# A change to a kernel

A Trainium2 kernel in raw Bass. Each change is traced through the code before it is run; then its result is given, and at the end why.

## The inputs

The reference program's inputs, by name, type and shape:

~~~text
x: float32 [6250, 96]
src: int32 [200000]
dst: int32 [200000]
edge_attr_17: float32 [200000, 17]
L0_gnn_W1: float32 [96, 17]
L0_gnn_b1: float32 [96]
L0_gnn_W2: float32 [96, 96]
L0_gnn_b2: float32 [96]
L0_gnn_Ws: float32 [96, 96]
L0_gnn_bs: float32 [96]
L0_gnn_Wn: float32 [96, 96]
L0_gnn_bn: float32 [96]
L1_gnn_W: float32 [96, 96]
L1_gnn_b: float32 [96]
~~~

## The kernel

This version passes the check below. Parts that the changes do not touch are left out, as marked.

~~~python
from contextlib import ExitStack
import concourse.bass as bass
from concourse import mybir
F32 = mybir.dt.float32
BF16 = mybir.dt.bfloat16
F16 = mybir.dt.float16
I32 = mybir.dt.int32
ALU = mybir.AluOpType
ACT = mybir.ActivationFunctionType
AX = mybir.AxisListType
P = 128
N = 6250
E = 200000
D = 96
DE = 17
D1 = D + 1
R = 3
PW = R * D1 + 1
TILES = -(-N // P)
LAST = N - (TILES - 1) * P
NPAD = TILES * P
Q = 7
TURNS = TILES // Q
J = 8
GE = J * P
GROUPS = -(-E // GE)
EPAD = GROUPS * GE
S = 4
STEPS = GROUPS // S
W = 96
WMAX = -(-NPAD // W)
HALF = 512
BP = 98
BQ = GROUPS // BP
EPS = 1e-5
PB = 10
KEYS = TILES * PB
SECTIONS = ((6, 1), (6, 2), (9, 3), (3, 4))
COUNTED = sum(turns for turns, _ in SECTIONS)
CG = COUNTED * S
MAXB = max(parts for _, parts in SECTIONS)
assert 2 * COUNTED + 1 == STEPS
assert GROUPS % S == 0 and TILES % Q == 0 and GROUPS % BP == 0
def after(it, wraps=0):
    return it + (2 + wraps)
def bank_start(bank):
    return S * sum(turns for turns, parts in SECTIONS if parts <= bank)
def gnn_program(nc, x, src_ids, src_cols, dst_ids, dst_flat, edge_attr, w1t, b1, w2t, b2, wst, bs, wnt, bn, w, b, out):
    table = [nc.dram_tensor("node_table0", (NPAD, D), F32, kind="Internal").ap(),
             nc.dram_tensor("node_table1", (NPAD, PW), BF16, kind="Internal").ap()]
    bounds_dram = nc.dram_tensor("bounds_dram", (3, GROUPS), I32, kind="Internal").ap()
    with ExitStack() as ctx:
        def sb(name, shape, dt=F32):
            return ctx.enter_context(nc.sbuf_tensor(name, shape, dt))
        def sem(name):
            return ctx.enter_context(nc.semaphore(name))
# ... lines 57 to 62 left out
        parts1 = parts1_rows[:, :, 0:R * D1].rearrange("p t (r d) -> p t r d", r=R)
        root = xc
        stat = sb("stat", [P, 4, TILES])
        acc = [sb(f"acc{n}", [D1, NPAD + W]) for n in range(2)]
        rel = sb("rel", [P, GROUPS, J])
        base_i = sb("base_i", [P, GROUPS], I32)
        base_f = sb("base_f", [P, GROUPS])
        bnd = sb("bnd", [BP, 3, BQ], I32)
        bounds = sb("bounds", [1, 3 * GROUPS], I32)
        dst_i = xc[:, :, :].rearrange("p t d -> p (t d)")[:, 0:GROUPS * J].bitcast(I32)
        dst_b = parts1_rows[0:BP, :, :].rearrange("p t d -> p (t d)")[:, 0:2 * BQ * GE].bitcast(I32)\
            .rearrange("p (q e) -> p q e", e=GE)
        iota = sb("iota", [P, W])
        ident = sb("ident", [P, P])
        idx = [sb(f"idx{s}", [P, J], I32) for s in range(S)]
        gat1 = [sb(f"gat{s}", [P, J, PW], BF16) for s in range(S)]
        gat0 = [t[:, :, :].rearrange("p j d -> p (j d)")[:, 0:2 * J * D].bitcast(F32).rearrange("p (j d) -> p j d", d=D)
                for t in gat1]
        arena = sb("arena", [P, S * GE + GE + 2 * J * D])
# ... lines 82 to 86 left out
        onehot = [sb(f"onehot{u}", [P, J, W], BF16) for u in range(2)]
        x_rel = sb("x_rel", [P, J])
        x_onehot = sb("x_onehot", [P, J, W], BF16)
# ... lines 90 to 94 left out
        iota16 = sb("iota16", [P, MAXB * P], F16)
        num_now = [sb(f"num_now{u}", [P, 2, J]) for u in range(2)]
        bad = sb("bad", [1, 8], I32)
        wide_f = sb("wide_f", [1, 8])
        bounds_f = sb("bounds_f", [1, CG])
        arena16 = arena[:, :].bitcast(F16)
        xc_flat = xc[:, :, :].rearrange("p t d -> p (t d)")
        key_hot = [arena16[:, u * J * KEYS:(u + 1) * J * KEYS].rearrange("p (j k) -> p j k", k=KEYS) for u in range(2)]
        low_hot = [arena16[:, 2 * J * KEYS:2 * J * KEYS + J * MAXB * P].rearrange("p (j k) -> p j k", k=MAXB * P),
                   xc_flat[:, 2 * CG * J:2 * CG * J + J * MAXB * P // 2].bitcast(F16).rearrange("p (j k) -> p j k", k=MAXB * P)]
        numbers = xc_flat[:, 0:2 * CG * J].rearrange("p (g c j) -> p g c j", c=2, j=J)
        work = [xc_flat[:, (2 + k) * CG * J:(3 + k) * CG * J].rearrange("p (g j) -> p g j", j=J) for k in range(4)]
        src_i = parts0[0][:, :, :, :].rearrange("p j r d -> p (j r d)")[:, 0:2 * CG * J].bitcast(I32)\
            .rearrange("p (g j) -> p g j", j=J)
        h16 = h_sb[:, :, :].rearrange("p t d -> p (t d)").bitcast(F16)
        def counts(parts):
            return h16[:, 0:TILES * S * parts * PB].rearrange("p (t s n) -> p t s n", s=S, n=parts * PB)
# ... lines 112 to 117 left out
        hid_ps = ctx.enter_context(nc.psum_tensor("hid_ps", [P, 2 * HALF], F32))
        w_ps = ctx.enter_context(nc.psum_tensor("w_ps", [P, J, P], F32))
        agg_ps = [ctx.enter_context(nc.psum_tensor(f"agg_ps{u}", [P, HALF], F32)) for u in range(2)]
        node_ps = ctx.enter_context(nc.psum_tensor("node_ps", [P, J, P], F32))
        at_ps = w_ps
        w_flat = w_ps[:, :, :].rearrange("p j n -> p (j n)")
        count_ps = [bank[:, half * HALF:half * HALF + KEYS] for bank in (hid_ps[:, :], w_flat) for half in range(2)]
        applied_ps = node_ps[:, :, :].rearrange("p j n -> p (j n)")[:, HALF:2 * HALF]
# ... lines 126 to 133 left out
        base_in = sem("base_in")
# ... lines 135 to 144 left out
        idx_in = slots("idx_in")
# ... lines 146 to 155 left out
        onehot_done = slots("onehot_done")
        agg_done = slots("agg_done")
        added = slots("added")
# ... lines 159 to 162 left out
        bad_ready = sem("bad_ready")
        src_in = sem("src_in")
        num_copied = sem("num_copied")
        hot_ready = sem("hot_ready")
        hot_used = sem("hot_used")
        counted = [sem(f"counted{k}") for k in range(MAXB)]
        count_copied = [sem(f"count_copied{k}") for k in range(MAXB)]
        applied = sem("applied")
        count_added = sem("count_added")
# ... lines 172 to 181 left out
        def nodes(t):
            return t.rearrange("(t p) d -> p t d", p=P)
        @block.sync
        def _(sp):
            sp.dma_start(dst_b, dst_flat.rearrange("(p q e) -> p q e", p=BP, e=GE)).then_inc(dstb_in, 16)
            sp.wait_ge(x_zeroed, 1)
            sp.dma_start(x_sb[:, 0:TILES - 1, :], nodes(x[0:(TILES - 1) * P, :])).then_inc(x_in, 16)
            sp.dma_start(x_sb[0:LAST, TILES - 1, :], x[(TILES - 1) * P:N, :]).then_inc(x_in, 16)
            sp.dma_start(dst_i, dst_ids).then_inc(dst_in, 16)
            for tile, array in ((w1t_sb[:, :], w1t), (b1_sb[:, :], b1), (w2t_sb[0:D, :], w2t), (w2t_sb[D:D1, :], b2),
                                (wst_sb[0:D, :], wst), (wst_sb[D:D1, :], bs), (wnt_sb[0:D, :], wnt),
                                (wnt_sb[D:D1, :], bn), (w_sb[0:D, 0:D], w), (w_sb[D:D1, 0:D], b)):
                sp.dma_start(tile, array).then_inc(weights_in, 16)
            for group in (*hid_done, *relu_done, w_done, msg_done, part1_done, rest_done, part2_done, part3_done,
                          onehot_done, agg_done, added):
                for slot in group:
                    sp.sem_inc(slot, 1)
            for start in (*count_copied, applied, count_added, hot_used, hot_used):
                sp.sem_inc(start, 1)
            sp.wait_ge(bounds_ready, 1)
            sp.dma_start(bounds_dram.rearrange("c (p q) -> p c q", p=BP), bnd[:, :, :]).then_inc(bounds_out, 16)
            sp.wait_ge(bounds_out, 16)
            sp.dma_start(bounds[:, :], bounds_dram.rearrange("c g -> (c g)").rearrange("(a n) -> a n", a=1)).then_inc(bounds_in, 16)
            sp.dma_start(base_i[:, :], bounds_dram[0:1, :].to_broadcast([P, GROUPS])).then_inc(base_in, 16)
            sp.wait_ge(h_ready, 1)
            sp.dma_start(nodes(table[0]), h_sb[:, :, 0:D]).then_inc(table_out, 16)
            with sp.Fori(0, STEPS) as it:
                for s in range(S):
                    g = it * S + s
                    sp.wait_ge(hid_done[1][s], after(it, -1))
                    sp.dma_start(ea[s][:, :], edge_attr[bass.ds(g, 1), :, :].rearrange("g c e -> (g c) e")).then_inc(ea_in[s], 16)
                    sp.wait_ge(msg_done[s], after(it, -1))
                    sp.dma_start(idx[s][:, :], src_ids[bass.ds(g, 1), :, :].rearrange("g p j -> (g p) j")).then_inc(idx_in[s], 16)
            for s in range(S):
                sp.wait_ge(agg_done[s], STEPS + 1)
            sp.dma_start(src_i, src_cols.rearrange("p (g j) -> p g j", j=J)).then_inc(src_in, 16)
            sp.wait_ge(table_ready, 1)
            sp.dma_start(nodes(table[1]), parts1_rows[:, :, :]).then_inc(table_out, 16)
            def second_ids(first):
                with sp.Fori(first, STEPS) as it:
                    for s in range(S):
                        g = it * S + s
                        sp.wait_ge(agg_done[s], after(it, STEPS - 1))
                        sp.dma_start(idx[s][:, :], src_ids[bass.ds(g, 1), :, :].rearrange("g p j -> (g p) j")).then_inc(idx_in[s], 16)
            sp.wait_ge(bad_ready, 1)
            wide = sp.value_load(bad[0:1, 0:1], min_val=0, max_val=8)
            with sp.If(wide > 0):
                second_ids(0)
            with sp.If(wide < 1):
                for s in range(S):
                    sp.sem_inc(idx_in[s], 16 * COUNTED)
                second_ids(COUNTED)
            for turn in range(TURNS):
                sp.wait_ge(out_ready, turn + 1)
                full = Q if turn < TURNS - 1 else Q - 1
                t0 = turn * Q
                sp.dma_start(nodes(out[t0 * P:(t0 + full) * P, :]), xc[:, t0:t0 + full, :]).then_inc(out_written, 16)
            sp.dma_start(out[(TILES - 1) * P:N, :], xc[0:LAST, TILES - 1, :]).then_inc(out_written, 16)
            sp.wait_ge(out_written, 16 * (TURNS + 1))
        @block.gpsimd
        def _(pool):
            pool.iota(iota[:, :], [[1, W]], base=0, channel_multiplier=0,
                      allow_small_or_imprecise_dtypes=True).then_inc(pool_consts, 1)
            pool.iota(shifts[:, :], [[W, WMAX]], base=0, channel_multiplier=0,
                      allow_small_or_imprecise_dtypes=True).then_inc(pool_consts, 1)
            pool.memset(ident[:, :], 0.0).then_inc(pool_consts, 1)
            pool.wait_ge(pool_consts, 3)
            pool.affine_select(out=ident[:, :], in_=ident[:, :], compare_op=ALU.not_equal, fill=1.0, base=0,
                               pattern=[[-1, P]], channel_multiplier=1).then_inc(pool_consts, 1)
            for n in range(2):
                pool.memset(acc[n][:, :], 0.0).then_inc(acc_ready, 1)
            pool.iota(iota16[:, :], [[1, MAXB * P]], base=0, channel_multiplier=0,
                      allow_small_or_imprecise_dtypes=True).then_inc(pool_consts, 1)
            def gathers(layer, gat, used, first):
                with pool.Fori(first, STEPS) as it:
                    for s in range(S):
                        pool.wait_ge(used[s], after(it, layer * STEPS - 1))
                        pool.nop(nofuse=True)
                        pool.wait_ge(idx_in[s], it * 16 + (16 * layer * STEPS + 16))
                        pool.nop(nofuse=True)
                        for j in range(J):
                            pool.indirect_dma_start(gat[s][:, j, :], None, table[layer],
                                                    bass.IndirectOffsetOnAxis(ap=idx[s][:, j:j + 1], axis=0)).then_inc(gat_in[layer][s], 16)
            pool.wait_ge(table_out, 16)
            gathers(0, gat0, msg_done, 0)
            pool.wait_ge(bad_ready, 1)
            wide = pool.value_load(bad[0:1, 0:1], min_val=0, max_val=8)
            pool.wait_ge(table_out, 32)
            with pool.If(wide > 0):
                gathers(1, gat1, agg_done, 0)
            with pool.If(wide < 1):
                gathers(1, gat1, agg_done, COUNTED)
        @block.scalar
        def _(act):
            def root_of(n):
                act.wait_ge(var_ready, n + 1)
                nc.scalar.activation(stat[:, 2, :], stat[:, 1, :], ACT.Sqrt).then_inc(std_ready, 1)
# ... lines 279 to 311 left out
            def sums(layer):
                act.wait_ge(added[S - 1], after(STEPS * (layer + 1) - 1))
                with act.Fori(0, TURNS) as it:
                    act.wait_ge(node_done, it + (TURNS * (layer + 1) + 1))
                    nc.scalar.activation(at, acc[layer][:, bass.ds(it * (Q * P), Q * P)].rearrange("p (q n) -> p q n", n=P),
                                         ACT.Copy).then_inc(copied, 1)
            sums(0)
            root_of(1)
# ... lines 320 to 325 left out
            with act.If(wide < 1):
                t0 = 0
                for turns, parts in SECTIONS:
                    with act.Fori(t0, t0 + turns) as t:
                        for s in range(S):
                            g = t * S + s
                            for k in range(parts):
                                act.wait_ge(counted[k], g + (1 - bank_start(k)))
                                if s == 0 and k == 0:
                                    act.wait_ge(applied, t + 1)
                                nc.scalar.activation(counts(parts)[:, :, s, k * PB:(k + 1) * PB],
                                                     count_ps[k].rearrange("p (t n) -> p t n", n=PB),
                                                     ACT.Copy).then_inc(count_copied[k], 1)
                    t0 += turns
            sums(1)
        @block.tensor
        def _(pe):
# ... lines 343 to 413 left out
            def gathered(it, s, turn):
                pe.wait_ge(gat_in[1][s], turn * (16 * J) + 16 * J)
                aggregate(it, s, it + STEPS, gat1[s][:, :, 0:R * D1].rearrange("p j (r d) -> p j r d", r=R), D1)
            def count(t, s, parts):
                g = t * S + s
                pe.wait_ge(hot_ready, g + 1)
                for k in range(parts):
                    pe.wait_ge(count_copied[k], g + (1 - bank_start(k)))
                    for j in range(J):
                        last = nc.tensor.matmul(count_ps[k], low_hot[s % 2][:, j, k * P:(k + 1) * P], key_hot[s % 2][:, j, :],
                                                start=(j == 0), stop=(j == J - 1))
                    last.then_inc(counted[k], 1)
                pe.sem_inc(hot_used, 1)
            def apply(t, parts):
                for k in range(parts):
                    pe.wait_ge(count_copied[k], t * S + (S + 1 - bank_start(k)))
                pe.wait_ge(count_added, t * S + 1)
                width = S * parts * PB
                for tile in range(TILES):
                    for r in range(R):
                        last = nc.tensor.matmul(applied_ps[0:D1, 0:width], parts1[:, tile, r, :],
                                                counts(parts)[:, tile, :, :].rearrange("p s n -> p (s n)"),
                                                start=(tile == 0 and r == 0), stop=(tile == TILES - 1 and r == R - 1))
                last.then_inc(applied, 1)
# ... lines 438 to 443 left out
            with pe.If(wide < 1):
                for s in range(S):
                    pe.sem_inc(agg_done[s], COUNTED)
                t0 = 0
                for turns, parts in SECTIONS:
                    with pe.Fori(t0, t0 + turns) as t:
                        for s in range(S):
                            count(t, s, parts)
                            gathered(t + COUNTED, s, t)
                        apply(t, parts)
                    t0 += turns
                for s in range(S):
                    gathered(STEPS - 1, s, COUNTED)
# ... lines 457 to 459 left out
        def _(dve):
            steps = [0]
            def step(ins):
                steps[0] += 1
                ins.then_inc(dve_step, 1)
                dve.wait_ge(dve_step, steps[0])
# ... lines 466 to 485 left out
            step(nc.vector.tensor_reduce(bnd[:, 0, :], dst_b, axis=AX.X, op=ALU.min))
            step(nc.vector.tensor_reduce(bnd[:, 1, :], dst_b, axis=AX.X, op=ALU.max))
            step(nc.vector.tensor_single_scalar(bnd[:, 1, :], bnd[:, 1, :], 1, ALU.add))
# ... lines 489 to 498 left out
            layernorm(0)
            dve.wait_ge(base_in, 16)
            step(nc.vector.tensor_copy(base_f[:, :], base_i[:, :]))
            step(nc.vector.tensor_tensor(rel[:, :, :], rel[:, :, :], base_f[:, :].unsqueeze(2).to_broadcast([P, GROUPS, J]), ALU.subtract))
# ... lines 503 to 509 left out
            step(nc.vector.tensor_tensor(bounds_f[:, :], bounds[:, GROUPS:GROUPS + CG], bounds[:, 0:CG], ALU.subtract))
            t0 = 0
            for n, (turns, parts) in enumerate(SECTIONS):
                step(nc.vector.tensor_reduce(wide_f[:, n:n + 1], bounds_f[:, t0 * S:(t0 + turns) * S], axis=AX.X, op=ALU.max))
                step(nc.vector.tensor_single_scalar(wide_f[:, n:n + 1], wide_f[:, n:n + 1], float(parts * PB), ALU.is_gt))
                t0 += turns
            step(nc.vector.reduce_sum(wide_f[:, 4:5], wide_f[:, 0:4], axis=AX.X))
            nc.vector.tensor_copy(bad[:, 0:1], wide_f[:, 4:5]).then_inc(bad_ready, 1)
# ... lines 518 to 525 left out
            def add_before(turn, s, layer, width):
                b = (s - 1) % S
                wraps = -1 if s == 0 else 0
                base = dve.snap(base_before, min_val=0, max_val=NPAD - 1)
                dve.wait_ge(agg_done[b], after(turn, wraps))
                dve.wait_ge(added[(s - 2) % S], after(turn, -1 if s < 2 else 0))
                to = acc[layer][0:width, bass.ds(base, W)]
                nc.vector.tensor_tensor(to, to, agg_ps[b % 2][0:width, 0:W], ALU.add).then_inc(added[b], 1)
# ... lines 534 to 569 left out
            def group1(it, s, first=False):
                g = it * S + s
                base = dve.value_load(bounds[0:1, bass.ds(g, 1)], min_val=0, max_val=NPAD - 1)
                compare(onehot[s % 2], rel[:, bass.ds(g, 1), :].rearrange("p g j -> p (g j)")).then_inc(onehot_done[s], 1)
                if not first:
                    add_before(it + STEPS, s, 1, D1)
                dve.reg_mov(base_before, base)
                further_windows(g, base, 1, D1)
# ... lines 578 to 596 left out
            def number():
                head = rel[:, 0:CG, :]
                dve.wait_ge(src_in, 16)
                high_i, low_i, part = work[0].bitcast(I32), work[1].bitcast(I32), work[2]
                step(nc.vector.tensor_single_scalar(high_i, src_i, 7, ALU.logical_shift_right))
                step(nc.vector.tensor_single_scalar(low_i, src_i, P - 1, ALU.bitwise_and))
                step(nc.vector.tensor_copy(numbers[:, :, 0, :], high_i))
                step(nc.vector.tensor_copy(numbers[:, :, 1, :], low_i))
                step(nc.vector.tensor_single_scalar(part, head, float(PB), ALU.is_ge))
                for k in range(2, MAXB):
                    step(nc.vector.scalar_tensor_tensor(part, head, float(k * PB), part, ALU.is_ge, ALU.add))
                step(nc.vector.scalar_tensor_tensor(numbers[:, :, 1, :], part, float(P), numbers[:, :, 1, :], ALU.mult, ALU.add))
                step(nc.vector.scalar_tensor_tensor(numbers[:, :, 0, :], numbers[:, :, 0, :], float(PB), head, ALU.mult, ALU.add))
                step(nc.vector.scalar_tensor_tensor(numbers[:, :, 0, :], part, float(-PB), numbers[:, :, 0, :], ALU.mult, ALU.add))
            def hot_rows(t, s, parts):
                g = t * S + s
                now = num_now[s % 2]
                nc.vector.tensor_copy(now[:, :, :], numbers[:, bass.ds(g, 1), :, :].rearrange("p g c j -> p (g c) j")).then_inc(num_copied, 1)
                dve.wait_ge(num_copied, g + 1)
                dve.wait_ge(hot_used, g + 1)
                for j in range(J):
                    nc.vector.tensor_scalar(key_hot[s % 2][:, j, :], iota16[:, 0:KEYS], now[:, 0, j:j + 1], None, ALU.is_equal)
                    last = nc.vector.tensor_scalar(low_hot[s % 2][:, j, 0:parts * P], iota16[:, 0:parts * P], now[:, 1, j:j + 1],
                                                   None, ALU.is_equal)
                last.then_inc(hot_ready, 1)
            def add_counted(t, it, parts):
                dve.wait_ge(applied, t + 1)
                dve.wait_ge(added[S - 1], after(it + STEPS, -1))
                for s in range(S):
                    base = dve.value_load(bounds[0:1, bass.ds(t * S + (s - S), 1)], min_val=0, max_val=NPAD - 1)
                    dve.wait_ge(count_added, t * S + (s - S + 1))
                    to = acc[1][:, bass.ds(base, parts * PB)]
                    nc.vector.tensor_tensor(to, to, applied_ps[0:D1, s * parts * PB:(s + 1) * parts * PB], ALU.add).then_inc(count_added, 1)
                dve.wait_ge(count_added, t * S + 1)
                dve.nop(nofuse=True)
            def both(t, parts, parts_before, first=False):
                for s in range(S):
                    hot_rows(t, s, parts)
                    if s == 1 and not first:
                        add_counted(t, t + COUNTED, parts_before)
                    group1(t + COUNTED, s, first=(first and s == 0))
# ... lines 638 to 645 left out
            with dve.If(wide < 1):
                for s in range(S):
                    dve.sem_inc(onehot_done[s], COUNTED)
                    dve.sem_inc(added[s], COUNTED)
                dve.wait_ge(table_ready, 1)
                number()
                t0 = 0
                before = None
                for turns, parts in SECTIONS:
                    both(t0, parts, before, first=(t0 == 0))
                    with dve.Fori(t0 + 1, t0 + turns) as t:
                        both(t, parts, parts)
                    t0 += turns
                    before = parts
                group1(STEPS - 1, 0)
                add_counted(COUNTED, STEPS - 1, before)
                for s in range(1, S):
                    group1(STEPS - 1, s)
            add_before(2 * STEPS, 0, 1, D1)
# ... lines 665 to 677 left out
def kernel(x, src, dst, edge_attr_17, L0_gnn_W1, L0_gnn_b1, L0_gnn_W2, L0_gnn_b2, L0_gnn_Ws, L0_gnn_bs,
# ... lines 679 to 682 left out
    def padded(a, fill):
        return np.concatenate([np.asarray(a), np.full((EPAD - E, *a.shape[1:]), fill, np.asarray(a).dtype)])
# ... lines 685 to 702 left out
    aps = [nc.dram_tensor(k, v.shape, mybir.dt.from_np(v.dtype), kind="ExternalInput").ap() for k, v in arrays.items()]
    out = nc.dram_tensor("out", (N, D), F32, kind="ExternalOutput").ap()
# ... lines 705 to 707 left out
~~~

## The check

Each version is built for the chip and then run in the instruction-level simulator with its race detector on. The run must end, and the outputs must be finite and agree with the reference within bounds. A version can fail by a data race, a semaphore race, a deadlock, NaN or inf, wrong values, a read of memory that it has not written, or a refusal by the build. The simulator fills memory that was never written with NaN and refuses most reads of bytes that still belong to an earlier tile.

## Change 1, to the kernel above

~~~diff
--- before.py
+++ after.py
@@ -33,22 +33,49 @@
 BP = 98
 BQ = GROUPS // BP
 EPS = 1e-5
-PB = 10
-KEYS = TILES * PB
-SECTIONS = ((6, 1), (6, 2), (9, 3), (3, 4))
-COUNTED = sum(turns for turns, _ in SECTIONS)
-CG = COUNTED * S
-MAXB = max(parts for _, parts in SECTIONS)
-assert 2 * COUNTED + 1 == STEPS
+BANKS = 4
+U = 2
+class Section:
+    def __init__(self, before, turns, groups, units, parts, nodes):
+        self.turns, self.groups, self.units, self.parts, self.nodes = turns, groups, units, parts, nodes
+        self.window = parts * nodes
+        self.keys = TILES * nodes
+        self.tiles = J // units
+        self.fills = groups * units * parts
+        self.adds = groups * units
+        self.turn0 = before.turn_end if before else 0
+        self.group0 = before.group_end if before else 0
+        self.fill0 = before.fill0 + before.turns * before.fills if before else 0
+        self.add0 = before.add0 + before.turns * before.adds if before else 0
+        self.turn_end = self.turn0 + turns
+        self.group_end = self.group0 + turns * groups
+    def group(self, t, c):
+        return t * self.groups + (self.group0 - self.turn0 * self.groups + c)
+    def fill(self, t, n):
+        return t * self.fills + (self.fill0 - self.turn0 * self.fills + n)
+    def add(self, t, n):
+        return t * self.adds + (self.add0 - self.turn0 * self.adds + n)
+def sections(*shapes):
+    made = []
+    for shape in shapes:
+        made.append(Section(made[-1] if made else None, *shape))
+    return made
+SECTIONS = sections((3, 8, 1, 1, 10), (3, 8, 2, 1, 10), (6, 6, 2, 2, 8), (5, 4, 2, 2, 10), (3, 4, 2, 3, 8))
+TURNS1 = SECTIONS[-1].turn_end
+CG = SECTIONS[-1].group_end
+SKIP = CG // S
+KEYS = max(x.keys for x in SECTIONS)
+LOWS = P * max(x.parts for x in SECTIONS)
+assert SKIP * S == CG and SKIP + TURNS1 == STEPS
+assert all(x.fills % BANKS == 0 and x.groups % 2 == 0 and x.keys <= HALF and x.adds * x.window <= HALF for x in SECTIONS)
 assert GROUPS % S == 0 and TILES % Q == 0 and GROUPS % BP == 0
 def after(it, wraps=0):
     return it + (2 + wraps)
-def bank_start(bank):
-    return S * sum(turns for turns, parts in SECTIONS if parts <= bank)
 def gnn_program(nc, x, src_ids, src_cols, dst_ids, dst_flat, edge_attr, w1t, b1, w2t, b2, wst, bs, wnt, bn, w, b, out):
     table = [nc.dram_tensor("node_table0", (NPAD, D), F32, kind="Internal").ap(),
              nc.dram_tensor("node_table1", (NPAD, PW), BF16, kind="Internal").ap()]
     bounds_dram = nc.dram_tensor("bounds_dram", (3, GROUPS), I32, kind="Internal").ap()
+    units_dram = nc.dram_tensor("units_dram", (2, U * GROUPS), I32, kind="Internal").ap()
     with ExitStack() as ctx:
         def sb(name, shape, dt=F32):
             return ctx.enter_context(nc.sbuf_tensor(name, shape, dt))
@@ -65,10 +92,11 @@
         stat = sb("stat", [P, 4, TILES])
         acc = [sb(f"acc{n}", [D1, NPAD + W]) for n in range(2)]
         rel = sb("rel", [P, GROUPS, J])
-        base_i = sb("base_i", [P, GROUPS], I32)
         base_f = sb("base_f", [P, GROUPS])
         bnd = sb("bnd", [BP, 3, BQ], I32)
+        bnd_units = sb("bnd_units", [BP, 2, U * BQ], I32)
         bounds = sb("bounds", [1, 3 * GROUPS], I32)
+        unit_bounds = sb("unit_bounds", [1, 2 * U * CG], I32)
         dst_i = xc[:, :, :].rearrange("p t d -> p (t d)")[:, 0:GROUPS * J].bitcast(I32)
         dst_b = parts1_rows[0:BP, :, :].rearrange("p t d -> p (t d)")[:, 0:2 * BQ * GE].bitcast(I32)\
             .rearrange("p (q e) -> p q e", e=GE)
@@ -85,6 +113,7 @@
                      for u in range(2)]
         parts0 = [sb(f"parts0_{u}", [P, J, R, D], BF16) for u in range(2)]
         onehot = [sb(f"onehot{u}", [P, J, W], BF16) for u in range(2)]
+        base_i = onehot[1][:, :, :].rearrange("p j n -> p (j n)")[:, 0:2 * GROUPS].bitcast(I32)
         x_rel = sb("x_rel", [P, J])
         x_onehot = sb("x_onehot", [P, J, W], BF16)
         stage = parts0[0][:, :, :, :].rearrange("p j r d -> p (j r d)")[:, 0:2 * Q * D1].bitcast(F32)\
@@ -92,23 +121,25 @@
         shifts = sb("shifts", [P, WMAX])
         at = parts0[1][0:D1, :, :, :].rearrange("p j r d -> p (j r d)")[:, 0:2 * Q * P].bitcast(F32)\
             .rearrange("p (q n) -> p q n", n=P)
-        iota16 = sb("iota16", [P, MAXB * P], F16)
+        iota16 = sb("iota16", [P, HALF], F16)
         num_now = [sb(f"num_now{u}", [P, 2, J]) for u in range(2)]
         bad = sb("bad", [1, 8], I32)
         wide_f = sb("wide_f", [1, 8])
-        bounds_f = sb("bounds_f", [1, CG])
+        spans = x_onehot[0:1, :, :].rearrange("p j n -> p (j n)")[:, 0:2 * U * CG].bitcast(F32)
         arena16 = arena[:, :].bitcast(F16)
         xc_flat = xc[:, :, :].rearrange("p t d -> p (t d)")
         key_hot = [arena16[:, u * J * KEYS:(u + 1) * J * KEYS].rearrange("p (j k) -> p j k", k=KEYS) for u in range(2)]
-        low_hot = [arena16[:, 2 * J * KEYS:2 * J * KEYS + J * MAXB * P].rearrange("p (j k) -> p j k", k=MAXB * P),
-                   xc_flat[:, 2 * CG * J:2 * CG * J + J * MAXB * P // 2].bitcast(F16).rearrange("p (j k) -> p j k", k=MAXB * P)]
+        low_hot = [arena16[:, 2 * J * KEYS:2 * J * KEYS + J * LOWS].rearrange("p (j k) -> p j k", k=LOWS),
+                   xc_flat[:, 2 * CG * J:2 * CG * J + J * LOWS // 2].bitcast(F16).rearrange("p (j k) -> p j k", k=LOWS)]
         numbers = xc_flat[:, 0:2 * CG * J].rearrange("p (g c j) -> p g c j", c=2, j=J)
-        work = [xc_flat[:, (2 + k) * CG * J:(3 + k) * CG * J].rearrange("p (g j) -> p g j", j=J) for k in range(4)]
+        work = [xc_flat[:, (2 + k) * CG * J:(3 + k) * CG * J].rearrange("p (g j) -> p g j", j=J) for k in range(3)]
         src_i = parts0[0][:, :, :, :].rearrange("p j r d -> p (j r d)")[:, 0:2 * CG * J].bitcast(I32)\
             .rearrange("p (g j) -> p g j", j=J)
+        unit_i, unit_f = [onehot[u][:, :, :].rearrange("p j n -> p (j n)")[:, 0:2 * U * CG].bitcast(dt)
+                          for u, dt in enumerate((I32, F32))]
         h16 = h_sb[:, :, :].rearrange("p t d -> p (t d)").bitcast(F16)
-        def counts(parts):
-            return h16[:, 0:TILES * S * parts * PB].rearrange("p (t s n) -> p t s n", s=S, n=parts * PB)
+        def counts(x):
+            return h16[:, 0:TILES * x.adds * x.window].rearrange("p (t w n) -> p t w n", w=x.adds, n=x.window)
         w1t_sb = sb("w1t_sb", [DE, D])
         b1_sb = sb("b1_sb", [D, 1])
         w2t_sb = sb("w2t_sb", [D1, D])
@@ -121,7 +152,7 @@
         node_ps = ctx.enter_context(nc.psum_tensor("node_ps", [P, J, P], F32))
         at_ps = w_ps
         w_flat = w_ps[:, :, :].rearrange("p j n -> p (j n)")
-        count_ps = [bank[:, half * HALF:half * HALF + KEYS] for bank in (hid_ps[:, :], w_flat) for half in range(2)]
+        count_ps = [bank[:, half * HALF:(half + 1) * HALF] for bank in (hid_ps[:, :], w_flat) for half in range(2)]
         applied_ps = node_ps[:, :, :].rearrange("p j n -> p (j n)")[:, HALF:2 * HALF]
         x_zeroed = sem("x_zeroed")
         x_in = sem("x_in")
@@ -161,12 +192,16 @@
         x_agg_done = sem("x_agg_done")
         x_added = sem("x_added")
         bad_ready = sem("bad_ready")
+        units_ready = sem("units_ready")
+        units_out = sem("units_out")
+        units_in = sem("units_in")
+        unit_in = sem("unit_in")
         src_in = sem("src_in")
         num_copied = sem("num_copied")
         hot_ready = sem("hot_ready")
         hot_used = sem("hot_used")
-        counted = [sem(f"counted{k}") for k in range(MAXB)]
-        count_copied = [sem(f"count_copied{k}") for k in range(MAXB)]
+        counted = sem("counted")
+        count_copied = sem("count_copied")
         applied = sem("applied")
         count_added = sem("count_added")
         stage_done = sem("stage_done")
@@ -196,13 +231,17 @@
                           onehot_done, agg_done, added):
                 for slot in group:
                     sp.sem_inc(slot, 1)
-            for start in (*count_copied, applied, count_added, hot_used, hot_used):
+            for start in (*[count_copied] * BANKS, applied, count_added, hot_used, hot_used):
                 sp.sem_inc(start, 1)
             sp.wait_ge(bounds_ready, 1)
             sp.dma_start(bounds_dram.rearrange("c (p q) -> p c q", p=BP), bnd[:, :, :]).then_inc(bounds_out, 16)
             sp.wait_ge(bounds_out, 16)
             sp.dma_start(bounds[:, :], bounds_dram.rearrange("c g -> (c g)").rearrange("(a n) -> a n", a=1)).then_inc(bounds_in, 16)
-            sp.dma_start(base_i[:, :], bounds_dram[0:1, :].to_broadcast([P, GROUPS])).then_inc(base_in, 16)
+            sp.dma_start(base_i, bounds_dram[0:1, :].to_broadcast([P, GROUPS])).then_inc(base_in, 16)
+            sp.dma_start(units_dram.rearrange("c (p q) -> p c q", p=BP), bnd_units[:, :, :]).then_inc(units_out, 16)
+            sp.wait_ge(units_out, 16)
+            sp.dma_start(unit_bounds[:, :].rearrange("a (c n) -> a c n", c=2),
+                         units_dram[:, 0:U * CG].rearrange("(a c) n -> a c n", a=1)).then_inc(units_in, 16)
             sp.wait_ge(h_ready, 1)
             sp.dma_start(nodes(table[0]), h_sb[:, :, 0:D]).then_inc(table_out, 16)
             with sp.Fori(0, STEPS) as it:
@@ -215,6 +254,7 @@
             for s in range(S):
                 sp.wait_ge(agg_done[s], STEPS + 1)
             sp.dma_start(src_i, src_cols.rearrange("p (g j) -> p g j", j=J)).then_inc(src_in, 16)
+            sp.dma_start(unit_i, units_dram[0:1, 0:U * CG].to_broadcast([P, U * CG])).then_inc(unit_in, 16)
             sp.wait_ge(table_ready, 1)
             sp.dma_start(nodes(table[1]), parts1_rows[:, :, :]).then_inc(table_out, 16)
             def second_ids(first):
@@ -229,8 +269,8 @@
                 second_ids(0)
             with sp.If(wide < 1):
                 for s in range(S):
-                    sp.sem_inc(idx_in[s], 16 * COUNTED)
-                second_ids(COUNTED)
+                    sp.sem_inc(idx_in[s], 16 * SKIP)
+                second_ids(SKIP)
             for turn in range(TURNS):
                 sp.wait_ge(out_ready, turn + 1)
                 full = Q if turn < TURNS - 1 else Q - 1
@@ -250,7 +290,7 @@
                                pattern=[[-1, P]], channel_multiplier=1).then_inc(pool_consts, 1)
             for n in range(2):
                 pool.memset(acc[n][:, :], 0.0).then_inc(acc_ready, 1)
-            pool.iota(iota16[:, :], [[1, MAXB * P]], base=0, channel_multiplier=0,
+            pool.iota(iota16[:, :], [[1, HALF]], base=0, channel_multiplier=0,
                       allow_small_or_imprecise_dtypes=True).then_inc(pool_consts, 1)
             def gathers(layer, gat, used, first):
                 with pool.Fori(first, STEPS) as it:
@@ -270,7 +310,7 @@
             with pool.If(wide > 0):
                 gathers(1, gat1, agg_done, 0)
             with pool.If(wide < 1):
-                gathers(1, gat1, agg_done, COUNTED)
+                gathers(1, gat1, agg_done, SKIP)
         @block.scalar
         def _(act):
             def root_of(n):
@@ -324,19 +364,16 @@
             act.wait_ge(bad_ready, 1)
             wide = act.value_load(bad[0:1, 0:1], min_val=0, max_val=8)
             with act.If(wide < 1):
-                t0 = 0
-                for turns, parts in SECTIONS:
-                    with act.Fori(t0, t0 + turns) as t:
-                        for s in range(S):
-                            g = t * S + s
-                            for k in range(parts):
-                                act.wait_ge(counted[k], g + (1 - bank_start(k)))
-                                if s == 0 and k == 0:
-                                    act.wait_ge(applied, t + 1)
-                                nc.scalar.activation(counts(parts)[:, :, s, k * PB:(k + 1) * PB],
-                                                     count_ps[k].rearrange("p (t n) -> p t n", n=PB),
-                                                     ACT.Copy).then_inc(count_copied[k], 1)
-                    t0 += turns
+                for x in SECTIONS:
+                    with act.Fori(x.turn0, x.turn_end) as t:
+                        for n in range(x.fills):
+                            window, part = divmod(n, x.parts)
+                            act.wait_ge(counted, x.fill(t, n + 1))
+                            if n == 0:
+                                act.wait_ge(applied, t + 1)
+                            nc.scalar.activation(counts(x)[:, :, window, part * x.nodes:(part + 1) * x.nodes],
+                                                 count_ps[n % BANKS][:, 0:x.keys].rearrange("p (t n) -> p t n", n=x.nodes),
+                                                 ACT.Copy).then_inc(count_copied, 1)
             sums(1)
         @block.tensor
         def _(pe):
@@ -414,25 +451,25 @@
             def gathered(it, s, turn):
                 pe.wait_ge(gat_in[1][s], turn * (16 * J) + 16 * J)
                 aggregate(it, s, it + STEPS, gat1[s][:, :, 0:R * D1].rearrange("p j (r d) -> p j r d", r=R), D1)
-            def count(t, s, parts):
-                g = t * S + s
-                pe.wait_ge(hot_ready, g + 1)
-                for k in range(parts):
-                    pe.wait_ge(count_copied[k], g + (1 - bank_start(k)))
-                    for j in range(J):
-                        last = nc.tensor.matmul(count_ps[k], low_hot[s % 2][:, j, k * P:(k + 1) * P], key_hot[s % 2][:, j, :],
-                                                start=(j == 0), stop=(j == J - 1))
-                    last.then_inc(counted[k], 1)
+            def count(x, t, c):
+                pe.wait_ge(hot_ready, x.group(t, c + 1))
+                for m in range(x.units * x.parts):
+                    unit, part = divmod(m, x.parts)
+                    n = c * x.units * x.parts + m
+                    pe.wait_ge(count_copied, x.fill(t, n + 1))
+                    for j in range(x.tiles):
+                        tile = unit * x.tiles + j
+                        last = nc.tensor.matmul(count_ps[n % BANKS][:, 0:x.keys], low_hot[c % 2][:, tile, part * P:(part + 1) * P],
+                                                key_hot[c % 2][:, tile, 0:x.keys], start=(j == 0), stop=(j == x.tiles - 1))
+                    last.then_inc(counted, 1)
                 pe.sem_inc(hot_used, 1)
-            def apply(t, parts):
-                for k in range(parts):
-                    pe.wait_ge(count_copied[k], t * S + (S + 1 - bank_start(k)))
-                pe.wait_ge(count_added, t * S + 1)
-                width = S * parts * PB
+            def apply(x, t):
+                pe.wait_ge(count_copied, x.fill(t, x.fills + BANKS))
+                pe.wait_ge(count_added, x.add(t, 1))
                 for tile in range(TILES):
                     for r in range(R):
-                        last = nc.tensor.matmul(applied_ps[0:D1, 0:width], parts1[:, tile, r, :],
-                                                counts(parts)[:, tile, :, :].rearrange("p s n -> p (s n)"),
+                        last = nc.tensor.matmul(applied_ps[0:D1, 0:x.adds * x.window], parts1[:, tile, r, :],
+                                                counts(x)[:, tile, :, :].rearrange("p w n -> p (w n)"),
                                                 start=(tile == 0 and r == 0), stop=(tile == TILES - 1 and r == R - 1))
                 last.then_inc(applied, 1)
             pe.wait_ge(bad_ready, 1)
@@ -443,17 +480,14 @@
                         gathered(it, s, it)
             with pe.If(wide < 1):
                 for s in range(S):
-                    pe.sem_inc(agg_done[s], COUNTED)
-                t0 = 0
-                for turns, parts in SECTIONS:
-                    with pe.Fori(t0, t0 + turns) as t:
+                    pe.sem_inc(agg_done[s], SKIP)
+                for x in SECTIONS:
+                    with pe.Fori(x.turn0, x.turn_end) as t:
                         for s in range(S):
-                            count(t, s, parts)
-                            gathered(t + COUNTED, s, t)
-                        apply(t, parts)
-                    t0 += turns
-                for s in range(S):
-                    gathered(STEPS - 1, s, COUNTED)
+                            for c in range(s * x.groups // S, (s + 1) * x.groups // S):
+                                count(x, t, c)
+                            gathered(t + SKIP, s, t)
+                        apply(x, t)
             with pe.Fori(0, TURNS) as it:
                 node_products(it, 2 * TURNS, w_sb, D1, D1)
         @block.vector
@@ -483,9 +517,13 @@
             dve.wait_ge(dve_step, steps[0])
             step(nc.vector.memset(w_sb[D:D1, D:D1], 1.0))
             dve.wait_ge(dstb_in, 16)
-            step(nc.vector.tensor_reduce(bnd[:, 0, :], dst_b, axis=AX.X, op=ALU.min))
-            step(nc.vector.tensor_reduce(bnd[:, 1, :], dst_b, axis=AX.X, op=ALU.max))
-            step(nc.vector.tensor_single_scalar(bnd[:, 1, :], bnd[:, 1, :], 1, ALU.add))
+            halves = dst_b.rearrange("p q (u e) -> p (q u) e", u=U)
+            step(nc.vector.tensor_reduce(bnd_units[:, 0, :], halves, axis=AX.X, op=ALU.min))
+            step(nc.vector.tensor_reduce(bnd_units[:, 1, :], halves, axis=AX.X, op=ALU.max))
+            nc.vector.tensor_single_scalar(bnd_units[:, 1, :], bnd_units[:, 1, :], 1, ALU.add).then_inc(units_ready, 1)
+            dve.wait_ge(units_ready, 1)
+            for n, op in enumerate((ALU.min, ALU.max)):
+                step(nc.vector.tensor_reduce(bnd[:, n, :], bnd_units[:, n, :].rearrange("p (q u) -> p q u", u=U), axis=AX.X, op=op))
             step(nc.vector.tensor_tensor(bnd[:, 2, :], bnd[:, 1, :], bnd[:, 0, :], ALU.subtract))
             nc.vector.tensor_single_scalar(bnd[:, 2, :], bnd[:, 2, :], W, ALU.is_gt).then_inc(bounds_ready, 1)
             dve.wait_ge(bounds_ready, 1)
@@ -498,7 +536,7 @@
             dve.wait_ge(x_in, 32)
             layernorm(0)
             dve.wait_ge(base_in, 16)
-            step(nc.vector.tensor_copy(base_f[:, :], base_i[:, :]))
+            step(nc.vector.tensor_copy(base_f[:, :], base_i))
             step(nc.vector.tensor_tensor(rel[:, :, :], rel[:, :, :], base_f[:, :].unsqueeze(2).to_broadcast([P, GROUPS, J]), ALU.subtract))
             dve.sem_inc(node_used, 1)
             with dve.Fori(0, TURNS) as it:
@@ -507,14 +545,16 @@
             dve.wait_ge(bounds_in, 16)
             dve.wait_ge(pool_consts, 5)
             dve.wait_ge(acc_ready, 2)
-            step(nc.vector.tensor_tensor(bounds_f[:, :], bounds[:, GROUPS:GROUPS + CG], bounds[:, 0:CG], ALU.subtract))
-            t0 = 0
-            for n, (turns, parts) in enumerate(SECTIONS):
-                step(nc.vector.tensor_reduce(wide_f[:, n:n + 1], bounds_f[:, t0 * S:(t0 + turns) * S], axis=AX.X, op=ALU.max))
-                step(nc.vector.tensor_single_scalar(wide_f[:, n:n + 1], wide_f[:, n:n + 1], float(parts * PB), ALU.is_gt))
-                t0 += turns
-            step(nc.vector.reduce_sum(wide_f[:, 4:5], wide_f[:, 0:4], axis=AX.X))
-            nc.vector.tensor_copy(bad[:, 0:1], wide_f[:, 4:5]).then_inc(bad_ready, 1)
+            dve.wait_ge(units_in, 16)
+            for n, x in enumerate(SECTIONS):
+                array, first = (bounds, GROUPS) if x.units == 1 else (unit_bounds, U * CG)
+                g0, g1 = x.group0 * x.units, x.group_end * x.units
+                step(nc.vector.tensor_tensor(spans[:, g0:g1], array[:, first + g0:first + g1], array[:, g0:g1], ALU.subtract))
+                step(nc.vector.tensor_reduce(wide_f[:, n:n + 1], spans[:, g0:g1], axis=AX.X, op=ALU.max))
+                step(nc.vector.tensor_single_scalar(wide_f[:, n:n + 1], wide_f[:, n:n + 1], float(x.window), ALU.is_gt))
+            n = len(SECTIONS)
+            step(nc.vector.reduce_sum(wide_f[:, n:n + 1], wide_f[:, 0:n], axis=AX.X))
+            nc.vector.tensor_copy(bad[:, 0:1], wide_f[:, n:n + 1]).then_inc(bad_ready, 1)
             windows = dve.alloc_register("dve_windows")
             dve.reg_mov(windows, 0)
             base_before = dve.alloc_register("base_before")
@@ -595,46 +635,62 @@
             dve.wait_ge(table_parts, 3)
             nc.vector.tensor_tensor(parts1[:, :, 2, 0:D], xc[:, :, :], parts1[:, :, 1, 0:D], ALU.subtract).then_inc(table_ready, 1)
             def number():
-                head = rel[:, 0:CG, :]
-                dve.wait_ge(src_in, 16)
-                high_i, low_i, part = work[0].bitcast(I32), work[1].bitcast(I32), work[2]
-                step(nc.vector.tensor_single_scalar(high_i, src_i, 7, ALU.logical_shift_right))
-                step(nc.vector.tensor_single_scalar(low_i, src_i, P - 1, ALU.bitwise_and))
-                step(nc.vector.tensor_copy(numbers[:, :, 0, :], high_i))
-                step(nc.vector.tensor_copy(numbers[:, :, 1, :], low_i))
-                step(nc.vector.tensor_single_scalar(part, head, float(PB), ALU.is_ge))
-                for k in range(2, MAXB):
-                    step(nc.vector.scalar_tensor_tensor(part, head, float(k * PB), part, ALU.is_ge, ALU.add))
-                step(nc.vector.scalar_tensor_tensor(numbers[:, :, 1, :], part, float(P), numbers[:, :, 1, :], ALU.mult, ALU.add))
-                step(nc.vector.scalar_tensor_tensor(numbers[:, :, 0, :], numbers[:, :, 0, :], float(PB), head, ALU.mult, ALU.add))
-                step(nc.vector.scalar_tensor_tensor(numbers[:, :, 0, :], part, float(-PB), numbers[:, :, 0, :], ALU.mult, ALU.add))
-            def hot_rows(t, s, parts):
-                g = t * S + s
-                now = num_now[s % 2]
+                part, node = work[1], work[2]
+                whole = work[0].bitcast(I32)
+                step(nc.vector.tensor_single_scalar(whole, src_i, 7, ALU.logical_shift_right))
+                step(nc.vector.tensor_copy(numbers[:, :, 0, :], whole))
+                step(nc.vector.tensor_single_scalar(whole, src_i, P - 1, ALU.bitwise_and))
+                step(nc.vector.tensor_copy(numbers[:, :, 1, :], whole))
+                step(nc.vector.tensor_copy(unit_f, unit_i))
+                step(nc.vector.tensor_tensor(unit_f.rearrange("p (g u) -> p g u", u=U),
+                                             base_f[:, 0:CG].unsqueeze(2).to_broadcast([P, CG, U]),
+                                             unit_f.rearrange("p (g u) -> p g u", u=U), ALU.subtract))
+                step(nc.vector.tensor_tensor(node.rearrange("p g (u j) -> p (g u) j", u=U),
+                                             rel[:, 0:CG, :].rearrange("p g (u j) -> p (g u) j", u=U),
+                                             unit_f.unsqueeze(2).to_broadcast([P, U * CG, J // U]), ALU.add))
+                for x in SECTIONS:
+                    groups = slice(x.group0, x.group_end)
+                    n = rel[:, groups, :] if x.units == 1 else node[:, groups, :]
+                    key, low, q = numbers[:, groups, 0, :], numbers[:, groups, 1, :], part[:, groups, :]
+                    step(nc.vector.scalar_tensor_tensor(key, key, float(x.nodes), n, ALU.mult, ALU.add))
+                    if x.parts > 1:
+                        step(nc.vector.tensor_single_scalar(q, n, float(x.nodes), ALU.is_ge))
+                        for k in range(2, x.parts):
+                            step(nc.vector.scalar_tensor_tensor(q, n, float(k * x.nodes), q, ALU.is_ge, ALU.add))
+                        step(nc.vector.scalar_tensor_tensor(low, q, float(P), low, ALU.mult, ALU.add))
+                        step(nc.vector.scalar_tensor_tensor(key, q, float(-x.nodes), key, ALU.mult, ALU.add))
+            def hot_rows(x, t, c):
+                g = x.group(t, c)
+                now = num_now[c % 2]
                 nc.vector.tensor_copy(now[:, :, :], numbers[:, bass.ds(g, 1), :, :].rearrange("p g c j -> p (g c) j")).then_inc(num_copied, 1)
-                dve.wait_ge(num_copied, g + 1)
-                dve.wait_ge(hot_used, g + 1)
+                dve.wait_ge(num_copied, x.group(t, c + 1))
+                dve.wait_ge(hot_used, x.group(t, c + 1))
                 for j in range(J):
-                    nc.vector.tensor_scalar(key_hot[s % 2][:, j, :], iota16[:, 0:KEYS], now[:, 0, j:j + 1], None, ALU.is_equal)
-                    last = nc.vector.tensor_scalar(low_hot[s % 2][:, j, 0:parts * P], iota16[:, 0:parts * P], now[:, 1, j:j + 1],
+                    nc.vector.tensor_scalar(key_hot[c % 2][:, j, 0:x.keys], iota16[:, 0:x.keys], now[:, 0, j:j + 1], None, ALU.is_equal)
+                    last = nc.vector.tensor_scalar(low_hot[c % 2][:, j, 0:x.parts * P], iota16[:, 0:x.parts * P], now[:, 1, j:j + 1],
                                                    None, ALU.is_equal)
                 last.then_inc(hot_ready, 1)
-            def add_counted(t, it, parts):
+            def add_counted(x, t):
                 dve.wait_ge(applied, t + 1)
-                dve.wait_ge(added[S - 1], after(it + STEPS, -1))
-                for s in range(S):
-                    base = dve.value_load(bounds[0:1, bass.ds(t * S + (s - S), 1)], min_val=0, max_val=NPAD - 1)
-                    dve.wait_ge(count_added, t * S + (s - S + 1))
-                    to = acc[1][:, bass.ds(base, parts * PB)]
-                    nc.vector.tensor_tensor(to, to, applied_ps[0:D1, s * parts * PB:(s + 1) * parts * PB], ALU.add).then_inc(count_added, 1)
-                dve.wait_ge(count_added, t * S + 1)
+                dve.wait_ge(added[S - 1], after(t + (SKIP + STEPS), -1))
+                array = bounds if x.units == 1 else unit_bounds
+                first = t * x.adds + ((x.group0 - x.turn0 * x.groups) * x.units - x.adds)
+                for n in range(x.adds):
+                    base = dve.value_load(array[0:1, bass.ds(first + n, 1)], min_val=0, max_val=NPAD - 1)
+                    dve.wait_ge(count_added, x.add(t, n + 1 - x.adds))
+                    to = acc[1][:, bass.ds(base, x.window)]
+                    nc.vector.tensor_tensor(to, to, applied_ps[0:D1, n * x.window:(n + 1) * x.window], ALU.add).then_inc(count_added, 1)
+                dve.wait_ge(count_added, x.add(t, 1))
                 dve.nop(nofuse=True)
-            def both(t, parts, parts_before, first=False):
-                for s in range(S):
-                    hot_rows(t, s, parts)
+            def both(x, t, x_before, first=False):
+                for s in range(S):
+                    for c in range(s * x.groups // S, (s + 1) * x.groups // S):
+                        hot_rows(x, t, c)
                     if s == 1 and not first:
-                        add_counted(t, t + COUNTED, parts_before)
-                    group1(t + COUNTED, s, first=(first and s == 0))
+                        add_counted(x_before, t)
+                    group1(t + SKIP, s, first=(first and s == 0))
+            dve.wait_ge(src_in, 16)
+            dve.wait_ge(unit_in, 16)
             dve.wait_ge(bad_ready, 1)
             wide = dve.value_load(bad[0:1, 0:1], min_val=0, max_val=8)
             with dve.If(wide > 0):
@@ -645,22 +701,17 @@
                         group1(it, s)
             with dve.If(wide < 1):
                 for s in range(S):
-                    dve.sem_inc(onehot_done[s], COUNTED)
-                    dve.sem_inc(added[s], COUNTED)
+                    dve.sem_inc(onehot_done[s], SKIP)
+                    dve.sem_inc(added[s], SKIP)
                 dve.wait_ge(table_ready, 1)
                 number()
-                t0 = 0
                 before = None
-                for turns, parts in SECTIONS:
-                    both(t0, parts, before, first=(t0 == 0))
-                    with dve.Fori(t0 + 1, t0 + turns) as t:
-                        both(t, parts, parts)
-                    t0 += turns
-                    before = parts
-                group1(STEPS - 1, 0)
-                add_counted(COUNTED, STEPS - 1, before)
-                for s in range(1, S):
-                    group1(STEPS - 1, s)
+                for x in SECTIONS:
+                    both(x, x.turn0, before, first=(before is None))
+                    with dve.Fori(x.turn0 + 1, x.turn_end) as t:
+                        both(x, t, x)
+                    before = x
+                add_counted(before, TURNS1)
             add_before(2 * STEPS, 0, 1, D1)
             with dve.Fori(0, TURNS) as it:
                 o = xc[:, bass.ds(it * Q, Q), :]
~~~

### Trace

1. Hunks in order.
 - Constants: `SECTIONS` becomes five `Section` objects; `SKIP`, `TURNS1`, `LOWS` and `BANKS` are new, and `KEYS` is redefined; `units_dram` is added.
 - SBUF: `base_i` now lies in `onehot[1]`; `bnd_units` and `unit_bounds` are new; `spans` lies in `x_onehot`; `iota16` is `HALF` wide; `low_hot`, `work`, `unit_i`, `unit_f` and `counts(x)` are resized or new.
 - PSUM: `count_ps` is four whole banks.
 - Semaphores: `units_ready`, `units_out`, `units_in` and `unit_in` are new; `counted` and `count_copied` become single.
 - SP: unit DMAs, and starts on `count_copied`. Pool: `SKIP`. ACT and PE: loops over fills.
 - DVE: bounds, width test, `number`, `hot_rows`, `add_counted`, `both`, and the tail of the counted branch.

2. Section arithmetic.
 - turns 3, 3, 6, 5, 3: `TURNS1` = 20. Groups 24+24+36+20+12 = 116, so `SKIP` = 29 and 29+20 = 49 = `STEPS`.
 - Fills per turn 8, 16, 24, 16, 24, all multiples of 4. Keys are at most 490. `adds * window` = 80, 160, 192, 160, 192, all within 512. The asserts hold.

3. Do the views fit?
 - `arena` holds 4096+1024+1536 = 6656 fp32, which is 13312 fp16. `key_hot` takes 7840 and `low_hot[0]` 3072: 10912.
 - `xc_flat` has 4704; `low_hot[1]` ends at 1856+1536 = 3392, and `work[2]` ends at 5*928 = 4640.
 - `src_i` needs 1856 of 2304. `unit_i` and `spans` need 464 of 768. `base_i` needs 392 of 768.
 - `counts` needs 49*192 = 9408 fp16. Even a 96-wide `h_sb` has exactly 9408.
 - SBUF growth is +1856+64-784-384 = 752 bytes. The full total cannot be formed because allocations are left out.

4. Bounds. `halves` splits each group's 1024 edges into two runs of 512, so the unit index is 2g+u.
 - Is `bnd_units` complete when SP reads it? SP waits `bounds_ready`, whose increment is issued after `dve.wait_ge(units_ready, 1)`. Ordered.
 - `units_out` reaches 16 before the read back, and DVE waits `units_in` before the width test.
 - `wide_f` uses columns 0 to 5 of 8.
 - The unit split matches tiles 0-3 and 4-7 only if edges run as j*128+p. That is fixed in left-out lines of `kernel`, and no verdict is placed on it.

5. Aliases.
 - `base_i` in `onehot[1]` is copied under `base_in` before any layer-0 comparison.
 - `unit_i` is loaded after SP sees `agg_done[s] >= STEPS + 1` on all four slots, so the layer-0 products no longer read `onehot[0]`. DVE waits `unit_in` before both `If` branches, so neither branch writes over an incoming DMA.
 - `number()` completes each operation through `step`, so reuse of `work`, `unit_f` and `low_hot[1]` is ordered. Numerically, `node` = rel + (base - unit base), the destination relative to its unit.

6. Count banks.
 - Four starts; PE waits `x.fill(t, n + 1)`. Fill 0 needs 1; fill 4 needs 5, i.e. four starts plus ACT's copy of fill 0, the same bank. `fills % BANKS == 0` keeps the rotation across turns.
 - ACT waits `counted >= fill + 1`. The Trainium skill's TensorE engine page has matmuls completing in program order, so one counter identifies the fills.
 - All starts come from SP well before the `src_in` and `unit_in` transfers on which DVE's counted branch depends, so they are not mixed with ACT's increments.
 - `apply` at turn 0 waits 8+4 = 12: four starts and eight copies. Closed.

7. Could DVE and PE block each other within a turn?
 - Section 0 has 8 groups: each s handles two. DVE's c=2 and c=3 need PE to finish c=0 and c=1, which precede `gathered` at s=0 on PE. No cycle.
 - Section 2 has ranges 0:1, 1:3, 3:4, 4:6 on both engines, matching.
 - `apply(t)` waits `x.add(t, 1)`, which DVE supplies at turn t after s=1's rows. Those rows need counts only from turn t, which PE reaches after `apply(t-1)`, or from the end of turn t-1, which PE reaches before it. Closed.

8. Base indices in `add_counted`. Section 1 at t=4: 4*16 + (0-16) = 48, the first unit of group 24. Section 4 at t=20: 20*8 + (72-8) = 224, last 231 of 232. Correct.

9. `dve.wait_ge(added[S - 1], after(t + (SKIP + STEPS), -1))`: who reaches that value?
 - `added[3]` has 1 from SP. By the end of layer 0 it has 50, which `sums(0)` waits for as `after(48)`. `dve.sem_inc(added[s], SKIP)` makes it 79.
 - In layer 1 it rises only in `add_before` with s=0, where b=3. At t=0 the first `group1` skips `add_before`.
 - At t=1, `group1(30, 0)` runs before `add_counted` at s=1, giving 80. The wait is for 1+29+49+1 = 80. Met.
 - At t=10 the wait is 89; `group1(39, 0)` has made it 89. Met.
 - At t=19 the wait is 98; `group1(48, 0)` has made it 98. Met.

10. The tail. The old code issued `group1(STEPS - 1, 0)`, then `add_counted(COUNTED, STEPS - 1, before)`, waiting for after(97, -1) = 98, which that `group1` had just supplied. The new code has no group step left and calls `add_counted(before, TURNS1)` with t=20.
 - `applied >= 21` is met: one start plus 20 applies.
 - The next wait is after(20+78, -1) = 99. `added[3]` stands at 98 after turn 19, because s=1, 2, 3 increment slots 0, 1, 2.
 - The missing increment is in `add_before(2 * STEPS, 0, 1, D1)`, which stands after `add_counted` on the same DVE stream.

11. Can another increment supply the 99th?
 - `sums(1)` on ACT waits after(97) = 99 as the final value: 1+49+29+20 = 99, and the twentieth layer-1 increment is exactly that last `add_before`.
 - `further_windows` is left out. The printed `x_added` is the separate semaphore of that path, and one extra increment to `added[3]` would contradict the counts the passing version waits for.
 - DVE therefore waits on its own later instruction.

12. Which branch? The hang lies in `dve.If(wide < 1)`. If any span exceeded its window, the other branch would run and avoid it. The section shapes look cut to the input's spans, so the counted branch is expected, though the input is not printed.

13. Weighing. Storage, bank rotation, aliases and per-turn waits close. The remaining doubt is the branch taken and the edge order in step 4, which would give wrong values only after the run ended. The tail wait of step 10 holds on every schedule of the counted branch, so the forecast is that DVE stops at `added[3] >= 99` with 98 present, and ACT, PE and SP stall behind it.

Verdict before the run: it deadlocks (chance of passing: 4 in 100).

### Result

The version failed with a data race.

~~~text
RaceCondition: Single-core race (core 0)
WRITE(arena) without proper synchronization with prior op READ(arena) which is PE instruction #6812, but this WRITE is only synchronized with PE instructions through #6811.
Prior Instruction I-2892 :  PE Matmult wait:S[count_copied]>=R[PE_tmp_2888] out=[dt.float32@hid_ps_set:[[1024, 128], [1, 490]]] in=[dt.float16@arena_set:[[13312, 128], [1, 490]], dt.float16@arena_set+7840:[[13312, 128], [1, 128]]] start_tensor_calc=True stop_tensor_calc=False tile_size=(128, 128) tile_position=(0, 0) 
Current Instruction I-8707 : DVE TensorScalarPtr wait:S[hot_used]>=3 out=[dt.float16@arena_set:[[13312, 128], [1, 490]]] in=[dt.float16@iota16_set:[[512, 128], [1, 490]], dt.float32@num_now0_set:[[16, 128], [1, 1]]] op0=AluOpType.is_equal reverse0=False op1=AluOpType.bypass reverse1=False apply_transpose=False is_tensor_scalar_addr=False is_scalar_tensor_tensor=False is_tensor_tensor_scan=False negate_second_output=False 
~~~

## Trying a fix

The DVE `TensorScalarPtr` waiting `hot_used >= 3` is turn 0, `c` = 2, rewriting `key_hot[0]`; PE #6812 is group 0's first `count` matmul. Two increments are SP starts; the third is `pe.sem_inc(hot_used, 1)`, which is not a matmul completion. Formerly `group1(..., 1)` waited `agg_done[0]` before `s` = 2 reused the buffer. The new `c` loop reuses it before that wait. A repair needs completion of group `c - 2`. `counted` supplies it on its last matmul; at `c` = 0 the previous turn's total stays exact across sections, and a zero count need not be waited for. Step 10's deadlock is also real: `added[3]` stands at 98, but the tail's preceding add increments `added[2]` to 99, so the tail must wait for that slot.

~~~diff
--- before.py
+++ after.py
@@ -200,5 +200,4 @@
         num_copied = sem("num_copied")
         hot_ready = sem("hot_ready")
-        hot_used = sem("hot_used")
         counted = sem("counted")
         count_copied = sem("count_copied")
@@ -232,5 +231,5 @@
                 for slot in group:
                     sp.sem_inc(slot, 1)
-            for start in (*[count_copied] * BANKS, applied, count_added, hot_used, hot_used):
+            for start in (*[count_copied] * BANKS, applied, count_added):
                 sp.sem_inc(start, 1)
             sp.wait_ge(bounds_ready, 1)
@@ -463,5 +462,4 @@
                                                 key_hot[c % 2][:, tile, 0:x.keys], start=(j == 0), stop=(j == x.tiles - 1))
                     last.then_inc(counted, 1)
-                pe.sem_inc(hot_used, 1)
             def apply(x, t):
                 pe.wait_ge(count_copied, x.fill(t, x.fills + BANKS))
@@ -665,5 +663,7 @@
                 nc.vector.tensor_copy(now[:, :, :], numbers[:, bass.ds(g, 1), :, :].rearrange("p g c j -> p (g c) j")).then_inc(num_copied, 1)
                 dve.wait_ge(num_copied, x.group(t, c + 1))
-                dve.wait_ge(hot_used, x.group(t, c + 1))
+                done = x.fill(t, max(c - 1, 0) * x.units * x.parts)
+                if not isinstance(done, int) or done > 0:
+                    dve.wait_ge(counted, done)
                 for j in range(J):
                     nc.vector.tensor_scalar(key_hot[c % 2][:, j, 0:x.keys], iota16[:, 0:x.keys], now[:, 0, j:j + 1], None, ALU.is_equal)
@@ -671,7 +671,7 @@
                                                    None, ALU.is_equal)
                 last.then_inc(hot_ready, 1)
-            def add_counted(x, t):
+            def add_counted(x, t, slot=S - 1):
                 dve.wait_ge(applied, t + 1)
-                dve.wait_ge(added[S - 1], after(t + (SKIP + STEPS), -1))
+                dve.wait_ge(added[slot], after(t + (SKIP + STEPS), -1))
                 array = bounds if x.units == 1 else unit_bounds
                 first = t * x.adds + ((x.group0 - x.turn0 * x.groups) * x.units - x.adds)
@@ -712,5 +712,5 @@
                         both(x, t, x)
                     before = x
-                add_counted(before, TURNS1)
+                add_counted(before, TURNS1, S - 2)
             add_before(2 * STEPS, 0, 1, D1)
             with dve.Fori(0, TURNS) as it:
~~~

`c` = 2 now waits for `counted >= 1`, group 0's last matmul; later PE increments follow the counted ones. At `c` = 0 DVE waits for the previous turn's last count, whose inputs are already issued, so no cycle appears. The tail waits for `added[2] >= 99`, met after turn 19, and the final `add_before` then supplies `added[3]`. The remaining risk is another order formerly supplied by `agg_done`, and the left-out edge order, which could give wrong values. Chance of passing: 82 in 100.

The patched version passed the check.

The run confirms that both faults are gone in the counted branch; neither repair was run alone, and the patched version was not run on a chip. The race is cured with more order than needed. At `c` = 0 the buffer needs only group `c - 2`, the last but one of the previous turn, but DVE also waits for that turn's last group.

## Why change 1 failed

The Trainium skill's PSUM page states that a separate sequencer increment proves dispatch, not completion; this rule decides the race. In the passing kernel, one count per `s` let the `agg_done` wait in `group1` cover the matmuls before each reuse. A chip could overwrite operands still being read.

For the tail, an engine cannot meet a wait whose last needed increment stands later in its own stream.

The trace in hindsight. No step tested the reuse of `key_hot` and `low_hot` from one group to a later one. Step 7 reached the place: "DVE's c=2 and c=3 need PE to finish c=0 and c=1". It asked only about deadlock, and the wait on `hot_used` showed only that the matmuls of those groups had been dispatched, not that they had finished. The separate `pe.sem_inc(hot_used, 1)` called for a second look, because at `s` = 1 both refills come before the `agg_done[0]` wait in `group1`. Step 13's claim that the per-turn waits close is therefore false, and so is its claim that the only remaining doubt is the branch and the edge order.

Steps 9 to 11 recount correctly, but the first run never reached the tail, because the race in turn 0 comes first. The forecast of a deadlock was wrong because the trace had not found the race.

Step 3 miscounts `bnd_units`: 2*4*4 is 32 bytes, not 64, so growth is 720 bytes, not 752.

To carry over. When a change lets one loop step refill a double buffer more often, check each reuse against a completion increment attached to the last reader, or to a later matmul of the same engine, since a separate `sem_inc` on PE may have been safe only through some other wait once per step.
